# A change to a kernel

A Trainium2 kernel in raw Bass. Each change is traced through the code before it is run; then its result is given, and at the end why.

## The inputs

From the reference program:

~~~python
kernel_name = 'mk_decoder_postln_d1_seqx_r8_2cd312'
~~~

The reference program's inputs, by name, type and shape:

~~~text
x: float32 [16, 256, 128]
ctx_768: float32 [16, 64, 96]
mask_BxS_bk0: bool [16, 256]
L0_attn_Wq: float32 [128, 128]
L0_attn_bq: float32 [128]
L0_attn_Wk: float32 [128, 128]
L0_attn_bk: float32 [128]
L0_attn_Wv: float32 [128, 128]
L0_attn_bv: float32 [128]
L0_attn_gamma: float32 [128]
L0_attn_beta: float32 [128]
L0_xattn_Wq: float32 [128, 128]
L0_xattn_Wkv: float32 [256, 96]
L0_ffn_ln1_w: float32 [2, 128]
L0_ffn_ln1_b: float32 [2, 128]
L0_ffn_ln2_w: float32 [2, 128]
L0_ffn_ln2_b: float32 [2, 128]
L0_ffn_wq: float32 [2, 128, 128]
L0_ffn_wk: float32 [2, 128, 128]
L0_ffn_wv: float32 [2, 128, 128]
L0_ffn_wo: float32 [2, 128, 128]
L0_ffn_bq: float32 [2, 128]
L0_ffn_bk: float32 [2, 128]
L0_ffn_bv: float32 [2, 128]
L0_ffn_bo: float32 [2, 128]
L0_ffn_gate_w: float32 [2, 128, 8]
L0_ffn_gate_b: float32 [2, 8]
L0_ffn_e_w1: float32 [2, 8, 128, 512]
L0_ffn_e_b1: float32 [2, 8, 512]
L0_ffn_e_w2: float32 [2, 8, 512, 128]
L0_ffn_e_b2: float32 [2, 8, 128]
~~~

## The kernel

This version passes the check below. Parts that the changes do not touch are left out, as marked.

~~~python
from contextlib import ExitStack
import numpy as np
import concourse.bass as bass
from concourse import mybir
ALU = mybir.AluOpType
ACT = mybir.ActivationFunctionType
AX = mybir.AxisListType
F32 = mybir.dt.float32
F32R = mybir.dt.float32r
U8 = mybir.dt.uint8
U32 = mybir.dt.uint32
P = 128
B = 16
T = 256
NT = T // P
C = 128
H = 16
DH = C // H
S4 = 4
TC = 64
CC = 96
E = 8
FF = 512
FC = FF // P
K2 = 2
TILES = (K2 * B * T + E * (T - 1)) // T
BIAS_ROWS = (("a_bk", C), ("a_bv", C), ("l0_bv", C), ("l0_bo", C), ("l1_bv", C), ("l1_bo", C), ("m0_b2", E * C))
M0_B2 = sum(width for _, width in BIAS_ROWS[:-1])
WIN = 3
HROWS = WIN * DH
MROW = S4 * HROWS
MREND = MROW + 8
PASSES = B // 2
SCALE = float(DH) ** -0.5
BIG = float(2 ** 32)
HIDE = -1.0e30
# ... lines 37 to 42 stand in the diff
    transpose = -19
    project = -16
# ... lines 45 to 51 stand in the diff
PV_LAG = 2
OUTPUT_SLOTS = {"self": 11, "ffn": 5, "ctx": 7}
PV_GROUPS = {"self": (1, 1, 1, 1, 2, 2, 3, 3, 3, 3, 4, 4), "ctx": (1, 1, 2, 2)}
PV_GROUPS["ffn"] = PV_GROUPS["self"]
SCORE_ROUNDS = [(s, t, u) for s in range(S4) for t, u in ((0, None), (1, 0), (1, 1))]
class Unit:
    def __init__(self, kind, wq, wk, wv, wo=None, bq=None, bk=None, bk2=None, bv2=None, bo2=None, ln_w=None, ln_b=None):
        self.kind, self.n, self.attend, self.groups = kind, ROUNDS[kind], ATTEND[kind], PV_GROUPS[kind]
        self.outputs = self.attend + self.n + PV_LAG
        self.wq, self.wk, self.wv, self.wo = wq, wk, wv, wo
        self.bq, self.bk, self.bk2, self.bv2, self.bo2 = bq, bk, bk2, bv2, bo2
        self.ln_w, self.ln_b = ln_w, ln_b
class Signal:
    def __init__(self, sem, units, per=1):
        self.sem, self.before, total = sem, [], 0
# ... lines 67 to 69 left out
    def at(self, g, n=1):
        return self.before[g] + n
# ... lines 72 to 77 left out
    def sem(self, g):
        return self.sems[g % len(self.sems)]
    def at(self, g):
        return self.value[g]
class Bank:
    def __init__(self, tensor):
        self.tensor, self.sem, self.value = tensor, None, 0
    def take(self, pe):
        if self.sem is not None:
            pe.wait_ge(self.sem, self.value)
    def until(self, sem, value):
        self.sem, self.value = sem, value
# ... lines 90 to 102 left out
def rest(slots):
    for _ in range(slots):
        yield
def decoder(nc, ins, out):
    top = ExitStack()
    with top:
# ... lines 109 to 114 left out
        banks = [top.enter_context(nc.psum_tensor(n, [P, 512], F32))
                 for n in ("scores0", "scores1", "scores2", "weights0", "weights1", "values", "tokens", "mixed")]
        score_banks, weight_banks, OB, tokens, mixed = banks[0:3], banks[3:5], banks[5], banks[6], banks[7]
# ... lines 118 to 121 left out
        windows = [nc.dram_tensor(f"windows{n}", [S4, WIN, DH * S4, 2 * T], F32).ap() for n in range(2)]
        routed_rows = nc.dram_tensor("routed_rows", [E * B * T + T, C], F32).ap()
        expert_rows = nc.dram_tensor("expert_rows", [TILES * T, C], F32).ap()
# ... lines 125 to 129 left out
        max_rows = const("max_rows", [P, 1 + S4])
# ... lines 131 to 136 left out
        Q = [const(f"queries{n}", [P, S4, T], F32R) for n in range(LANES)]
# ... lines 138 to 147 left out
        negmax = [const(f"negmax{n}", [P, NT, S4, S4]) for n in range(2)]
        maxparts = [const(f"maxparts{n}", [P, NT, P], F32R) for n in range(2)]
        M8 = [const(f"maxrows{n}", [S4 * 8, T], F32R) for n in range(2)]
# ... lines 151 to 159 left out
        norms = {n: [const(f"{what}_{n}", [P, NT] + more) for what, more in
                     (("stats", [6]), ("meanvar", [2]), ("vareps", []), ("rstd", []))] for n in ("pre", "post", "last", "route")}
# ... lines 162 to 215 left out
        tile_number, multiples = const("tile_number", [P, TILES]), const("multiples", [P, B])
        upto = const("upto", [P, E, E])
        tile_expert, tile_place = const("tile_expert", [1, TILES], U32), const("tile_place", [1, TILES], U32)
# ... lines 219 to 229 left out
        def ones_against_maxima(dve, n, heads=S4):
            for a in range(heads):
                i = dve.tensor_scalar(K[n][MROW:MREND, 4 * a:4 * a + 4, :],
                                      max_rows[MROW:MREND, 0:1, None].to_broadcast([MREND - MROW, S4, T]),
# ... lines 234 to 236 left out
        with setup_ctx, nc.Block() as block:
            hide_image = setup_ctx.enter_context(nc.sbuf_tensor("hide_image", [P, P], F32))
            max_row_part = setup_ctx.enter_context(nc.sbuf_tensor("max_row_part", [P, S4, 2], F32))
# ... lines 240 to 244 left out
            def _(pool):
# ... lines 246 to 254 left out
                pool.affine_select(out=max_row_part[:], in_=max_row_part[:], compare_op=ALU.not_equal, fill=1.0,
                                   base=-MROW, pattern=[[-1, S4], [-S4, 2]],
# ... lines 257 to 271 left out
                pool.iota(tile_number[:], pattern=[[1, TILES]], base=0, channel_multiplier=0,
# ... lines 273 to 286 left out
            def _(dve):
# ... lines 288 to 294 left out
                dve.tensor_reduce(max_rows[:, 1:1 + S4], max_row_part[:], AX.X, ALU.add).then_inc(sem_setup, 1)
# ... lines 296 to 316 left out
        units = [Unit("self", w["a_wq"], w["a_wk"], w["a_wv"], bq=w["a_bq"], bk2=w["a_bk_parts"], bv2=w["a_bv_parts"])] * B
        units += [Unit("ctx", w["x_wq"], w["x_wk"], w["x_wv"])] * B
        for n in range(2):
            of = lambda name: w[f"l{n}_{name}"]
            units += [Unit("ffn", of("wq"), of("wk"), of("wv"), wo=of("wo"), bq=of("bq"), bk=of("bk"), bv2=of("bv_parts"),
                           bo2=of("bo_parts"), ln_w=of("ln1_w"), ln_b=of("ln1_b"))] * B
        first_slot = []
        for g, U in enumerate(units):
            at = first_slot[g - 1] + units[g - 1].n + (3 if units[g - 1].kind == "ctx" else 0) if g % (3 * B) else 0
            if g % (3 * B):
                last = units[g - 1]
                at = max(at, first_slot[g - 1] + last.attend + last.n - U.attend,
                         first_slot[g - 1] + last.outputs + OUTPUT_SLOTS[last.kind] - U.outputs - 2)
            if g % (3 * B) >= LANES:
                before = units[g - LANES]
                at = max(at, first_slot[g - LANES] + before.attend + before.n - 1 - AT.stack)
# ... lines 333 to 337 left out
        fetched, resid_loaded, stored = transfers("fetched", LANES, 1), transfers("resid_loaded", LANES, 1), transfers("stored", 2, 1)
        windows_stored, stacked = transfers("windows_stored", 2, S4), transfers("stacked", LANES, S4 + 1)
        maxrows_placed = transfers("maxrows_placed", LANES, S4)
        tok_by_dve, tok_by_pool = signal("tok_by_dve", {"self": 1, "ffn": 1}), signal("tok_by_pool", {"ctx": 1})
# ... lines 342 to 346 left out
        maxparts_ready, maxT_ready, maxrows_taken = signal("maxparts_ready"), signal("maxT_ready"), signal("maxrows_taken")
        st_ready, exp_done = signal("st_ready", ROUNDS), signal("exp_done", ROUNDS)
        masked = signal("masked", {"self": 12, "ffn": 12})
        pv_done = signal("pv_done", {kind: groups[-1] for kind, groups in PV_GROUPS.items()})
        o_taken, oT_ready, ao_ready = signal("o_taken"), signal("oT_ready"), signal("ao_ready")
        aoT_ready, aoT_taken, y_ready = (signal(n, {"ffn": 1}) for n in ("aoT_ready", "aoT_taken", "y_ready"))
        res_ready = signal("res_ready")
        norm_var = {"pre": signal("pre_var", {"ffn": 1}), "post": signal("post_var", {"self": 1}),
                    "last": signal("last_var", {"self": 1, "ctx": 1})}
        norm_rstd = {"pre": signal("pre_rstd", {"ffn": 1}), "post": signal("post_rstd", {"self": 1}),
                     "last": signal("last_rstd", {"self": 1, "ctx": 1})}
        norm_var["route"], norm_rstd["route"] = signal("route_var", {"ffn": 1}), signal("route_rstd", {"ffn": 1})
# ... lines 359 to 363 left out
        logits_ready, gap_ready, gate_ready = (by_sequence(n) for n in ("route_logits_ready", "route_gap_ready", "route_gate_ready"))
        mask_ready, ranks_ready, ranks_taken = (by_sequence(n) for n in ("route_mask_ready", "route_ranks_ready", "route_ranks_taken"))
        slots_ready, scattered = by_sequence("slots_ready"), by_sequence("scattered", 2, NT * K2)
        gathered_ready, combined = by_sequence("gathered_ready", LANES, NT * K2), by_sequence("combined")
        def parts_of(g):
            if units[g].kind != "ctx":
# ... lines 370 to 372 left out
        def tok_ready(g):
            made = tok_by_pool if units[g].kind == "ctx" else tok_by_dve
# ... lines 375 to 381 left out
        def ctx_keys(g):
            flat = K[g % LANES][:, 0:S4, :].rearrange("p h t -> p (h t)")
            return flat.rearrange("p (s a k) -> p s a k", s=S4, a=S4)
        def routes(g):
            return 2 * B <= g < 3 * B
# ... lines 387 to 406 left out
        def sp_fetch(sp, g):
# ... lines 408 to 412 left out
            if by is not None:
                sp.wait_ge(stored.sem(by), stored.at(by))
            sp.dma_start(xin[g % LANES][:], src).then_inc(fetched.sem(g), 16)
            yield
        def sp_spread(sp, g):
            n = T + TC if units[g].kind == "ctx" else 2 * T
# ... lines 419 to 422 left out
            for a in range(S4):
# ... lines 424 to 426 left out
        def sp_stack(sp, g):
            n = TC if units[g].kind == "ctx" else T
# ... lines 429 to 433 left out
            src = windows[g % 2].rearrange("a w (d s) t -> (a w d) s t", s=S4)
            sp.dma_start(Q[g % LANES][0:MROW].bitcast(F32), src[:, :, 0:T]).then_inc(stacked.sem(g), 16)
            for a in range(S4):
                rows = slice(a * HROWS, (a + 1) * HROWS)
                keys = ctx_keys(g)[rows, :, a, :] if units[g].kind == "ctx" else K[g % LANES][rows, S4 * a:S4 * a + S4, :]
                sp.dma_start(keys.bitcast(F32), src[rows, :, T:T + n]).then_inc(stacked.sem(g), 16)
            yield
        def sp_maxrows(sp, g):
            sp.wait_ge(maxrows_taken.sem, maxrows_taken.at(g))
            for s in range(S4):
                sp.dma_start(Q[g % LANES][MROW:MREND, s, :].bitcast(F32),
                             M8[g % 2][8 * s:8 * s + 8, :].bitcast(F32)).then_inc(maxrows_placed.sem(g), 16)
# ... lines 446 to 455 left out
        def sp_store(sp, g):
            sp.wait_ge(res_ready.sem, res_ready.at(g))
            sp.dma_start(target(g), res[g % 2][:]).then_inc(stored.sem(g), 16)
            yield
# ... lines 460 to 464 left out
        def sp_clear(sp):
            rows = routed_rows[0:E * B * T].rearrange("(i p n) c -> i p (n c)", p=P, n=4)
            for n in range(E * B * T // 512):
                sp.dma_start(rows[n], zeros[:]).then_inc(sem_rows_cleared, 16)
                yield from rest(2)
# ... lines 470 to 475 left out
        def sp_stages(g):
            U, at = units[g], first_slot[g]
            combined = ((AT.prepare, 2, sp_combined),) if g >= 3 * B else ()
            spread = () if U.kind == "ctx" else ((AT.spread, 1, sp_spread),)
            return combined + spread + ((AT.fetch - (6 if U.kind == "ctx" else 0), 2, sp_fetch), (AT.stack, 1, sp_stack),
                    (U.n + 2, 0, sp_maxrows), (U.attend + 2, 2, sp_resid), (U.outputs + OUTPUT_SLOTS[U.kind] + 1, 2, sp_store))
        def pe_transpose(pe, g):
            X, U = tokens, units[g]
            pe.wait_ge(*tok_ready(g))
            tokens_bank.take(pe)
# ... lines 486 to 491 left out
            tokens_bank.until(src_ready.sem, src_ready.at(g))
            yield
        def pe_project(pe, g):
            X, U, src = tokens, units[g], srcT[g % LANES]
            pe.wait_ge(src_ready.sem, src_ready.at(g))
            tokens_bank.take(pe)
            pe.matmul(X[:, 0:T], U.wq[:], src[:], start=True, stop=True)
            if U.kind == "ctx":
# ... lines 500 to 505 left out
            tokens_bank.until(qk_taken.sem, qk_taken.at(g))
            yield
        def pe_values_in(pe, g):
            X, U, src = tokens, units[g], srcT[g % LANES]
            tokens_bank.take(pe)
            if U.kind == "ctx":
# ... lines 512 to 518 left out
            tokens_bank.until(values_taken.sem, values_taken.at(g))
            yield
        def pe_scores(pe, g):
            U, keys, queries = units[g], K[g % LANES], Q[g % LANES]
            pe.wait_ge(stacked.sem(g), stacked.at(g))
            for r in range(U.n):
                bank = score_banks[scores_ready.at(g, r) % 3]
                if scores_ready.at(g, r) >= 3:
                    pe.wait_ge(max_taken.sem, max_taken.at(g, r - 2))
                if U.kind == "ctx":
                    t = r // 2
                    for k in range(2):
                        s = 2 * (r % 2) + k
                        i = pe.matmul(bank[:, k * 256:(k + 1) * 256], queries[0:MROW, s, t * P:(t + 1) * P],
                                      ctx_keys(g)[0:MROW, s].rearrange("p a k -> p (a k)"), start=True, stop=True)
                else:
                    s, t, u = SCORE_ROUNDS[r]
                    if t == 0:
                        pe.matmul(bank[:], queries[0:MROW, s, 0:P], keys[0:MROW, s::S4, 0:P], start=True, stop=False)
                        i = pe.matmul(bank[:], ident_r[:], hide[:, None, :].to_broadcast([P, 4, P]),
                                      start=False, stop=True)
                    else:
                        pe.matmul(bank[:], queries[0:MROW, s, P:T], keys[0:MROW, 8 * u + s:8 * u + 8:S4, :],
                                  start=True, stop=False)
                        i = pe.matmul(bank[:].rearrange("p (h k) -> p h k", h=2)[:, :, P:T], ident_r[:],
# ... lines 544 to 557 stand in the diff
            pe.wait_ge(maxrows_placed.sem(g), maxrows_placed.at(g))
            for r in range(U.n):
                bank = weight_banks[st_ready.at(g, r) % 2]
                if st_ready.at(g, r) >= 2:
                    pe.wait_ge(exp_done.sem, exp_done.at(g, r - 1))
                if U.kind == "ctx":
                    for k in range(2):
                        i = pe.matmul(bank[:, k * T:(k + 1) * T], ctx_keys(g)[0:MREND, r, 2 * k:2 * k + 2, :].rearrange("p a k -> p (a k)"),
                                      queries[0:MREND, r, :], start=True, stop=True)
                else:
                    pair, j = divmod(r, 6)
                    if j < 4:
                        s = 2 * pair + j // 2
                        for k in range(2):
                            a = 2 * (j % 2) + k
                            i = pe.matmul(bank[:, k * T:(k + 1) * T], keys[0:MREND, S4 * a + s, 0:P],
                                          queries[0:MREND, s, :], start=True, stop=True)
                    else:
                        s = 2 * pair + j - 4
                        for a in range(S4):
                            i = pe.matmul(bank[:, a * P:(a + 1) * P], keys[0:MREND, S4 * a + s, P:T],
# ... lines 579 to 581 left out
        def pe_values(pe, g):
# ... lines 583 to 586 left out
            for r in range(U.n):
                place = lambda r: probs[:, st_ready.at(g, r) % RING]
                if U.kind == "ctx":
# ... lines 590 to 598 left out
                else:
# ... lines 600 to 602 left out
                    if j == 3:
                        for s in (2 * pair, 2 * pair + 1):
                            for a in range(S4):
                                i = pe.matmul(OB[32 * a:32 * a + 32, (s % 2) * T:(s % 2 + 1) * T], values[:, 0, S4 * s + a, :],
# ... lines 607 to 609 left out
                    if j == 5:
                        for s in (2 * pair, 2 * pair + 1):
                            for a in range(S4):
                                i = pe.matmul(OB[32 * a:32 * a + 32, (s % 2) * T + P:(s % 2 + 1) * T], values[:, 1, S4 * s + a, :],
# ... lines 614 to 617 left out
        def pe_outputs(pe, g):
            X, U = mixed, units[g]
            pe.wait_ge(o_taken.sem, o_taken.at(g))
            mixed_bank.take(pe)
# ... lines 622 to 626 left out
            mixed_bank.until(ao_ready.sem, ao_ready.at(g))
            yield from rest(2)
            if U.kind == "ffn":
# ... lines 630 to 633 left out
                yield
                pe.wait_ge(aoT_taken.sem, aoT_taken.at(g))
                for t in range(NT):
                    cols = slice(t * C, (t + 1) * C)
                    pe.matmul(X[:, cols], aoT[:, t * P:(t + 1) * P], U.wo[:], start=True, stop=False)
                    i = pe.matmul(X[:, cols], ones2[:], U.bo2[:], start=False, stop=True)
                i.then_inc(y_ready.sem, 1)
                mixed_bank.until(res_ready.sem, res_ready.at(g))
                yield
        def pe_route(pe, g):
            X, q = tokens, g % B
            pe.wait_ge(routed_ready.sem, routed_ready.at(q))
            tokens_bank.take(pe)
            for t in range(NT):
                i = pe.transpose(X[:, t * P:(t + 1) * P], routed[q % 2][:, t, :], ident[:])
# ... lines 649 to 674 stand in the diff
        def act_source(act, g):
            X, U = tokens, units[g]
            act.wait_ge(transposed.sem, transposed.at(g))
            if g >= LANES and U.kind != "ctx":
                act.wait_ge(values_projected.sem, values_projected.at(g - LANES))
            if U.kind == "self":
                act.copy(keeprows[g % 2][0:2, :], X[0:2, T:2 * T])
            if U.kind == "ffn":
                i = act.activation(srcT[g % LANES][:], X[:, 0:T], ACT.Identity, bias=U.ln_b[:], scale=U.ln_w[:])
            else:
                i = act.copy(srcT[g % LANES][:], X[:, 0:T])
            i.then_inc(src_ready.sem, 1)
            yield
        def act_spread(act, g):
            n = T + TC if units[g].kind == "ctx" else 2 * T
# ... lines 690 to 693 left out
            for a in range(S4):
# ... lines 695 to 697 left out
        def act_project(act, g):
            X, U = tokens, units[g]
# ... lines 700 to 703 left out
            if U.kind == "ctx":
                i = act.copy(QK[:, 0:T + TC], X[:, 0:T + TC])
# ... lines 706 to 713 left out
        def act_values_in(act, g):
            X, U, lane = tokens, units[g], g % LANES
            act.wait_ge(values_projected.sem, values_projected.at(g))
            if g >= LANES:
                act.wait_ge(pv_done.sem, pv_done.at(g - LANES, units[g - LANES].groups[-1]))
            if U.kind == "ctx":
                for k in range(2):
                    rows = slice(k * TC, (k + 1) * TC)
                    i = act.copy(VX[lane][rows, :, 16 * k:16 * k + DH],
                                 X[rows, 0:C].rearrange("p (n k d) -> p n k d", k=2, d=DH)[:, :, k, :])
            else:
                for b in range(2):
                    i = act.activation(V[lane][:, :, 8 * b:8 * b + 8, 16 * b:16 * b + DH],
                                       X[:, 0:NT * C].rearrange("p (n h d) -> p n h d", n=NT, d=DH)[:, :, 8 * b:8 * b + 8, :],
                                       ACT.Relu if U.kind == "self" else ACT.Identity)
            i.then_inc(values_taken.sem, 1)
            yield
        def act_maxima(act, g):
# ... lines 732 to 738 stand in the diff
            for r in range(U.n):
                n = st_ready.at(g, r)
                act.wait_ge(st_ready.sem, n + 1)
                if n >= RING:
                    act.wait_ge(pv_done.sem, round_read[n - RING])
                bias = {}
                if U.kind == "self":
                    bias["bias"] = keybias[:, seq, 0:1] if r % 6 < 4 else keybias[:, seq, 1:2]
                act.activation(probs[:, n % RING], weight_banks[n % 2][:], ACT.Exp, scale=SCALE,
                               **bias).then_inc(exp_done.sem, 1)
                yield
        def act_outputs(act, g):
            U = units[g]
            act.wait_ge(pv_done.sem, pv_done.at(g, U.groups[-1]))
            if g >= 2:
                act.wait_ge(oT_ready.sem, oT_ready.at(g - 2))
            act.copy(O[g % 2][:], OB[:]).then_inc(o_taken.sem, 1)
            yield from rest(4)
            if U.kind == "ffn":
                act.wait_ge(aoT_ready.sem, aoT_ready.at(g))
                if units[g - 1].kind == "ffn":
                    act.wait_ge(y_ready.sem, y_ready.at(g - 1))
                act.copy(aoT[:], mixed[:, 0:T]).then_inc(aoT_taken.sem, 1)
            yield
        def act_route(act, g):
            q = g % B
            act.wait_ge(route_transposed.sem, route_transposed.at(q))
            if q:
                act.wait_ge(logits_ready.sem, logits_ready.at(q - 1))
            act.activation(routedT[:], tokens[:, 0:T], ACT.Identity, bias=w["m0_lnb"][:], scale=w["m0_lnw"][:]).then_inc(route_src.sem, 1)
            yield from rest(5)
            act.wait_ge(gap_ready.sem, gap_ready.at(q))
            act.activation(route_tanh[:, q], route_diff[:], ACT.Tanh, scale=0.5).then_inc(gate_ready.sem, 1)
# ... lines 772 to 780 stand in the diff
            for t in range(NT):
                i = dve.bn_stats(stats[:, t, :], z[:, t, :])
            step(i)
            stats_done = dve_steps[0]
            yield
            dve.wait_ge(dve_step, stats_done)
            for t in range(NT):
                i = dve.bn_aggr(meanvar[:, t, :], stats[:, t, :])
            step(i)
            settle(dve)
            dve.tensor_scalar(vareps[:], meanvar[:, :, 1], eps, None, ALU.add).then_inc(norm_var[which].sem, 1)
            yield
            if weight is not None:
                for t in range(NT):
                    i = dve.scalar_tensor_tensor(normed[:, t, :], z[:, t, :], meanvar[:, t, 0:1], weight[:],
                                                 ALU.subtract, ALU.mult)
# ... lines 797 to 804 left out
        def dve_relay(dve, g):
# ... lines 806 to 808 left out
            step(dve.memset(K[n][0:MREND, 0:S4, :].bitcast(F32), 0.0))
            settle(dve)
            if units[g].kind == "ctx":
                for a in range(S4):
                    i = dve.tensor_scalar(ctx_keys(g)[MROW:MREND, :, a, :],
                                          max_rows[MROW:MREND, 0:1, None].to_broadcast([MREND - MROW, S4, TC]),
# ... lines 815 to 819 left out
        def dve_prepare(dve, g):
            U, x, seq = units[g], xin[g % LANES], g % B
            if U.kind == "ctx":
# ... lines 823 to 836 left out
            if U.kind == "ffn":
                yield from norm_begin(dve, "pre", g, x, 1e-5)
# ... lines 839 to 848 left out
            yield from rest(1 if U.kind == "ffn" else 2)
            if g >= 2:
                dve.wait_ge(transposed.sem, transposed.at(g - 2))
            if U.kind == "ffn":
# ... lines 853 to 859 left out
        def dve_split(dve, g):
            U = units[g]
            dve.wait_ge(qk_taken.sem, qk_taken.at(g))
            alone = U.kind != "ctx" or units[g - 1].kind != "ctx"
# ... lines 864 to 869 left out
            n = T + TC if U.kind == "ctx" else 2 * T
# ... lines 871 to 873 left out
            if U.kind == "ctx":
# ... lines 875 to 882 left out
        def dve_scores(dve, g):
            U, most = units[g], negmax[g % 2]
            for r in range(U.n):
                n = scores_ready.at(g, r)
                dve.wait_ge(scores_ready.sem, n + 1)
                bank = score_banks[n % 3]
                if U.kind == "ctx":
                    t, s = r // 2, 2 * (r % 2)
                    i = dve.tensor_reduce(most[:, t, s:s + 2, :], bank[:].rearrange("p (s a k) -> p s a k", s=2, a=S4),
                                          AX.X, ALU.max, negate=True)
                else:
                    s, t, u = SCORE_ROUNDS[r]
                    heads = slice(0, 4) if t == 0 else slice(2 * u, 2 * u + 2)
                    i = dve.tensor_reduce(most[:, t, s, heads], bank[:].rearrange("p (a k) -> p a k", k=P * (t + 1)),
# ... lines 897 to 902 left out
            parts = maxparts[g % 2][:, :, 0:8 * S4].rearrange("p t (s h a) -> p t s h a", s=S4, h=2)
# ... lines 904 to 908 left out
        def dve_outputs(dve, g):
            U, X, ao, to, seq = units[g], mixed, AO[g % 2], res[g % 2], g % B
# ... lines 911 to 918 left out
            if g >= 2 and units[g - 2].kind == "ffn":
# ... lines 920 to 923 left out
            for t in range(NT):
                if U.kind == "ctx":
# ... lines 926 to 939 left out
            if g >= 2:
                dve.wait_ge(stored.sem(g - 2), stored.at(g - 2))
            if routes(g - 2):
                dve.wait_ge(routed_ready.sem, routed_ready.at((g - 2) % B))
            if U.kind == "self":
# ... lines 945 to 953 left out
                yield from norm_begin(dve, "post", g, to, 1e-8, weight=w["a_gamma"])
# ... lines 955 to 961 left out
                step(i)
            if U.kind == "ctx":
                dve.wait_ge(ao_ready.sem, ao_ready.at(g))
                step(dve.tensor_tensor(normed[:], ao[:], resid[g % LANES][:], ALU.add))
            if U.kind != "ffn":
                summed = dve_steps[0]
                yield
                dve.wait_ge(dve_step, summed)
                yield from norm_begin(dve, "last", g, normed, 1e-5)
                yield
                norm_end(dve, "last", g, normed, to).then_inc(res_ready.sem, 1)
            else:
                yield from rest(2)
                dve.wait_ge(y_ready.sem, y_ready.at(g))
                dve.tensor_tensor(to[:], resid[g % LANES][:], X[:, 0:NT * C].rearrange("p (t c) -> p t c", t=NT),
# ... lines 977 to 989 stand in the diff
            settle(dve)
            for t in range(NT):
                i = dve.max(route_top[:, t, :], route_logits[:, t, :])
            step(i)
            settle(dve)
            if q:
                dve.wait_ge(gate_ready.sem, gate_ready.at(q - 1))
            dve.tensor_tensor(route_diff[:], route_top[:, :, 0], route_top[:, :, 1], ALU.subtract).then_inc(gap_ready.sem, 1)
            for t in range(NT):
                i = dve.max_index(route_index[:, t, :], route_top[:, t, :], route_logits[:, t, :])
            step(i)
            settle(dve)
            step(dve.tensor_copy(chosen_e[:, q], route_index[:, :, 0:K2]))
            settle(dve)
            step(dve.tensor_tensor(hot[:], number[:, None, None, :].to_broadcast([P, NT, K2, E]),
# ... lines 1005 to 1007 left out
            yield from rest(3)
# ... lines 1009 to 1012 left out
            dve.tensor_tensor(taken[:], taken[:], X[:, NT * E:(NT + 1) * E], ALU.add).then_inc(ranks_taken.sem, 1)
# ... lines 1014 to 1021 left out
        def dve_stages(g):
            U = units[g]
            relay = ((AT.stack, 0, dve_relay),) if g in relaid else ()
            if routes(g):
                relay += ((U.outputs + 6, 2, dve_route),)
            return relay + ((AT.prepare - (1 if g >= 3 * B else 0), 2, dve_prepare), (AT.split, 1, dve_split), (0, 0, dve_scores),
                    (U.outputs + 1, 2, dve_outputs))
# ... lines 1029 to 1047 left out
        def pool_copy_high(pool, g):
            n = T + TC if units[g].kind == "ctx" else 2 * T
# ... lines 1050 to 1058 left out
            yield
        def pool_pre(pool, g):
            yield from pool_norm(pool, "pre", g)
        def pool_post(pool, g):
            yield from pool_norm(pool, "post", g)
        def pool_last(pool, g):
            yield from pool_norm(pool, "last", g)
        def pool_route(pool, g):
            q, (stats, meanvar, vareps, rstd) = g % B, norms["route"]
            yield from pool_norm(pool, "route", g)
            pool.wait_ge(norm_rstd["route"].sem, norm_rstd["route"].at(g))
            if q >= 2:
                pool.wait_ge(scattered.sem(q - 2), scattered.at(q - 2))
                pool.wait_ge(route_transposed.sem, route_transposed.at(q - 2))
            for t in range(NT):
# ... lines 1074 to 1080 stand in the diff
            for t in range(NT):
                for k in range(K2):
                    pool.indirect_dma_start(routed_rows[:, :], bass.IndirectOffsetOnAxis(ap=slot_index[q % 2][:, t, k:k + 1], axis=0),
                                            routed[q % 2][:, t, :], None).then_inc(scattered.sem(q), 16)
                    yield
        def pool_gather(pool, g):
            q = g % B
            if q >= LANES:
                pool.wait_ge(combined.sem, combined.at(q - LANES))
            for t in range(NT):
                for k in range(K2):
                    pool.indirect_dma_start(gathered[g % LANES][:, t, k, :], None, expert_rows[:, :],
                                            bass.IndirectOffsetOnAxis(ap=y_index[:, q, t, k:k + 1], axis=0)).then_inc(gathered_ready.sem(q), 16)
                    yield
        def pool_stages(g):
            U = units[g]
            side = ()
# ... lines 1098 to 1104 stand in the diff
                return side + ((AT.prepare + 1, 1, pool_pre), (AT.split, 1, pool_copy_high), (U.attend, 0, pool_attend))
            return ((AT.split, 1, pool_copy_high), (U.attend, 0, pool_attend), (U.outputs + 5, 1, pool_post),
                    (U.outputs + 9, 1, pool_last))
        def attention(items, extra=()):
            def emit(eng, stages, more=()):
                interleave([(first_slot[g] + at, rank, stage(eng, g)) for g in items for at, rank, stage in stages(g)] + list(more))
            with nc.Block() as block:
                @block.sync
                def _(sp):
                    emit(sp, sp_stages, [(0, 3, stage(sp)) for stage in extra])
                    for g in items[-2:]:
                        sp.wait_ge(stored.sem(g), stored.at(g))
                    sp.wait_ge(sem_late_dma, 16 * len(late))
                @block.tensor
                def _(pe):
                    emit(pe, pe_stages)
                @block.scalar
                def _(act):
                    emit(act, act_stages)
                @block.vector
                def _(dve):
                    emit(dve, dve_stages)
                @block.gpsimd
                def _(pool):
                    emit(pool, pool_stages)
        tokens_bank, mixed_bank = Bank(tokens), Bank(mixed)
        attention(range(3 * B), extra=[sp_late, sp_clear])
        def token_experts():
            WEIGHTS = 6
            hidden_banks, y_banks, token_banks = banks[0:3], banks[3:5], banks[5:7]
            lnw, lnb = w["m0_lnw"], w["m0_lnb"]
            one = [None] * TILES
# ... lines 1137 to 1140 left out
            rows_loaded, weights_loaded, stored = transfers("rows_loaded", LANES), transfers("weights_loaded", WEIGHTS, 4), transfers("stored", LANES)
            transposed, src_ready = signal("transposed"), signal("src_ready")
            hidden_ready, gelu_done, y_ready, y_taken = signal("hidden_ready", 2), signal("gelu_done", 2), signal("y_ready"), signal("y_taken")
# ... lines 1144 to 1146 left out
            y_of = [flat[:, LANES * FC * T + n * NT * C:LANES * FC * T + (n + 1) * NT * C] for n in range(LANES)]
# ... lines 1148 to 1153 left out
            results = expert_rows.rearrange("(b p n) c -> b p (n c)", p=P, n=NT)
# ... lines 1155 to 1160 left out
            past = flat[0:1, own:own + TILES * E].rearrange("p (j e) -> p j e", j=TILES)
            which, skipped = (flat[0:1, own + TILES * E + n * TILES:own + TILES * E + (n + 1) * TILES] for n in range(2))
            pairs = B * NT * K2
            flat = flat[:, own + (E + 2) * TILES:]
            moved = flat[:, 0:pairs * E].rearrange("p (j e) -> p j e", j=pairs)
            shifted = flat[:, pairs * E:pairs * E + pairs]
            def sp_rows(sp, j):
                b = sp.value_load(tile_place[0:1, j:j + 1], min_val=0, max_val=E * B)
                if j >= LANES:
                    sp.wait_ge(transposed.sem, transposed.at(j - LANES))
                sp.dma_start(xin[j % LANES][:].rearrange("p n c -> p (n c)"),
                             blocks[bass.ds(b, 1)].rearrange("o p f -> p (o f)")).then_inc(rows_loaded.sem(j), 16)
                yield
            def sp_weights(sp, j):
                lane = j % WEIGHTS
                e = sp.value_load(tile_expert[0:1, j:j + 1], min_val=0, max_val=E - 1)
                if j >= WEIGHTS:
                    sp.wait_ge(y_taken.sem, y_taken.at(j - WEIGHTS))
                sp.dma_start(hidden_w[lane], ins["m0_w1"][bass.ds(e, 1)].rearrange("o p f -> p (o f)")).then_inc(weights_loaded.sem(j), 16)
                sp.dma_start(hidden_b[lane], ins["m0_b1"][:, bass.ds(e, 1), :].rearrange("p o c -> p (o c)")).then_inc(weights_loaded.sem(j), 16)
# ... lines 1181 to 1189 stand in the diff
                pe.wait_ge(rows_loaded.sem(j), rows_loaded.at(j))
                if j >= 2:
                    pe.wait_ge(src_ready.sem, src_ready.at(j - 2))
                for t in range(NT):
                    i = pe.transpose(bank[:, t * P:(t + 1) * P], xin[j % LANES][:, t, :], ident[:])
                i.then_inc(transposed.sem, 1)
                yield
            def pe_hidden(pe, j):
                pe.wait_ge(src_ready.sem, src_ready.at(j))
                pe.wait_ge(weights_loaded.sem(j), weights_loaded.at(j))
                for half in range(2):
                    n = hidden_ready.at(j, half)
                    if n >= 3:
                        pe.wait_ge(gelu_done.sem, n - 2)
                    for k in range(2):
# ... lines 1205 to 1209 left out
            def pe_out(pe, j):
                y = y_banks[j % 2]
                if j >= 2:
                    pe.wait_ge(y_taken.sem, y_taken.at(j - 2))
# ... lines 1214 to 1222 left out
            def act_rows(act, j):
# ... lines 1224 to 1228 left out
            def act_hidden(act, j):
# ... lines 1230 to 1240 left out
            def dve_out(dve, j):
                dve.wait_ge(y_ready.sem, y_ready.at(j))
                if j >= LANES:
                    dve.wait_ge(stored.sem(j - LANES), stored.at(j - LANES))
                dve.tensor_tensor(y_of[j % LANES].rearrange("p (t c) -> p t c", t=NT),
                                  y_banks[j % 2][:, 0:NT * C].rearrange("p (t c) -> p t c", t=NT),
                                  out_b[j % WEIGHTS][:, None, :].to_broadcast([P, NT, C]), ALU.add).then_inc(y_taken.sem, 1)
                yield
            def dve_table(dve):
# ... lines 1250 to 1261 left out
                done(dve.tensor_tensor(past, tile_number[0:1, :, None].to_broadcast([1, TILES, E]),
                                       ends[0:1, None, :].to_broadcast([1, TILES, E]), ALU.is_ge))
# ... lines 1264 to 1267 left out
                done(dve.tensor_tensor(past, past, short[0:1, None, :].to_broadcast([1, TILES, E]), ALU.mult))
# ... lines 1269 to 1271 left out
                dve.tensor_copy(tile_place[:], skipped).then_inc(table_ready, 1)
                done(dve.tensor_tensor(shift, ends, tiles, ALU.subtract))
                done(dve.scalar_tensor_tensor(shift, shift, float(T), region[:], ALU.mult, ALU.subtract))
                e_of, s_of = (x[:].rearrange("p b t k -> p (b t k)") for x in (chosen_e, slot))
                done(dve.tensor_tensor(moved, number[:, None, :].to_broadcast([P, pairs, E]),
                                       e_of[:, :, None].to_broadcast([P, pairs, E]), ALU.is_equal))
                done(dve.tensor_tensor(moved, moved, shift[:, None, :].to_broadcast([P, pairs, E]), ALU.mult))
                done(dve.tensor_reduce(shifted, moved, AX.X, ALU.add))
                done(dve.tensor_tensor(y_index[:].rearrange("p b t k -> p (b t k)"), shifted, s_of, ALU.add))
                done(dve.tensor_scalar(gates[:, :, :, 0], route_tanh[:], 0.5, 0.5, ALU.mult, ALU.add))
                done(dve.tensor_scalar(gates[:, :, :, 1], route_tanh[:], -0.5, 0.5, ALU.mult, ALU.add))
            def emit(eng, *stages):
                interleave([(2 * j + at, rank, stage(eng, j)) for j in range(TILES) for at, rank, stage in stages])
            with nc.Block() as block:
                @block.sync
                def _(sp):
# ... lines 1288 to 1302 stand in the diff
                    emit(dve, (5, 0, dve_out))
        token_experts()
        attention(range(3 * B, 4 * B))
        def sequence_experts():
            gw, gb, lnw, lnb = (w[n] for n in ("m1_gw", "m1_gb", "m1_lnw", "m1_lnb"))
            hidden_banks, y_banks, tokens, gate_bank = banks[0:3], banks[3:5], banks[5], banks[6]
            one = [None] * B
            def signal(name, per=1):
                return Signal(semaphore("expert_" + name), one, per)
            def transfers(name, lanes_of, per):
                return LaneSignal([semaphore(f"expert_{name}{n}") for n in range(lanes_of)], one, per)
            fetched, base_loaded, weights_loaded = transfers("fetched", LANES, 1), transfers("base_loaded", LANES, 2), transfers("weights_loaded", LANES, 4 * K2)
            stored = transfers("stored", 2, 1)
            tok_ready, transposed, src_ready, logits_ready = (signal(n) for n in ("tok_ready", "transposed", "src_ready", "logits_ready"))
            diff_ready, chosen, halves_ready, weights_ready, spread_ready, cw_ready = (
                signal(n) for n in ("diff_ready", "chosen", "halves_ready", "weights_ready", "spread_ready", "cw_ready"))
            hidden_ready, gelu_done, y_ready = (signal(n, 2 * K2) for n in ("hidden_ready", "gelu_done", "y_ready"))
            base_ready, y_taken, res_ready = signal("base_ready"), signal("y_taken", K2), signal("res_ready")
# ... lines 1321 to 1342 left out
            def sp_weights(sp, q):
# ... lines 1344 to 1356 left out
            def sp_store(sp, q):
                sp.wait_ge(res_ready.sem, res_ready.at(q))
                sp.dma_start(out[q].rearrange("(n t) c -> t n c", t=P), res[q % 2][:]).then_inc(stored.sem(q), 16)
                yield
            def pe_gate(pe, q):
# ... lines 1362 to 1364 left out
                for t in range(NT):
                    i = pe.transpose(tokens[:, t * P:(t + 1) * P], tok[q % 2][:, t, :], ident[:])
# ... lines 1367 to 1372 left out
                yield from rest(3)
# ... lines 1374 to 1390 left out
            def pe_out(pe, q):
                lane = q % LANES
                for r in range(2 * K2):
                    e, t = divmod(r, 2)
                    if t == 0:
                        if q:
                            pe.wait_ge(y_taken.sem, y_taken.at(q - 1, e + 1))
# ... lines 1398 to 1403 left out
            def act_gate(act, q):
# ... lines 1405 to 1409 left out
                act.activation(srcT[q % LANES][:], tokens[:, 0:T], ACT.Identity, bias=lnb[:], scale=lnw[:],
                               accum_out=hsum[q % 2][:]).then_inc(src_ready.sem, 1)
                yield from rest(2)
# ... lines 1413 to 1415 left out
            def act_hidden(act, q):
# ... lines 1417 to 1448 left out
            def dve_gate(dve, q):
# ... lines 1450 to 1460 left out
                yield from rest(2)
# ... lines 1462 to 1472 left out
                yield from rest(2)
# ... lines 1474 to 1480 left out
                if q >= LANES:
                    dve.wait_ge(y_taken.sem, y_taken.at(q - LANES, K2))
# ... lines 1483 to 1485 left out
            def dve_out(dve, q):
# ... lines 1487 to 1490 left out
                for e in range(K2):
                    dve.wait_ge(y_ready.sem, y_ready.at(q, 2 * e + 2))
                    i = dve.scalar_tensor_tensor(total, y_banks[e][:, 0:NT * C], cw2[lane][:, e:e + 1], total, ALU.mult, ALU.add)
                    i.then_inc(y_taken.sem, 1)
                    yield from rest(2 - e)
                    dve.wait_ge(y_taken.sem, y_taken.at(q, e + 1))
# ... lines 1497 to 1502 left out
                if q >= 2:
                    dve.wait_ge(stored.sem(q - 2), stored.at(q - 2))
# ... lines 1505 to 1531 left out
            def emit(eng, *stages):
                interleave([(4 * q + at, rank, stage(eng, q)) for q in range(B) for at, rank, stage in stages])
            with nc.Block() as block:
                @block.sync
                def _(sp):
                    emit(sp, (-14, 1, sp_fetch), (-5, 0, sp_weights), (-1, 1, sp_base), (12, 2, sp_store))
                    for q in range(B - 2, B):
                        sp.wait_ge(stored.sem(q), stored.at(q))
                @block.tensor
                def _(pe):
                    emit(pe, (0, 0, pe_hidden), (3, 1, pe_out), (-8, 2, pe_gate))
                @block.scalar
                def _(act):
                    emit(act, (0, 0, act_hidden), (-8, 1, act_gate))
                @block.vector
                def _(dve):
                    emit(dve, (4, 0, dve_out), (-12, 1, dve_gate))
                @block.gpsimd
                def _(pool):
                    emit(pool, (-11, 0, pool_first), (8, 0, pool_last), (2, 1, pool_base))
        sequence_experts()
def _by_lane(a):
    return a.reshape(a.shape[:-1] + (S4, S4, DH)).swapaxes(-3, -2).swapaxes(-2, -1).reshape(a.shape)
# ... lines 1555 to 1584 left out
def kernel(**inputs):
    import concourse.bacc as _bacc
    from concourse.bass_utils import run_bass_kernel_spmd as _run
# ... lines 1588 to 1594 left out
    return r.results[0]["out"]
~~~

## The check

Each version is built for the chip and then run in the instruction-level simulator with its race detector on. The run must end, and the outputs must be finite and agree with the reference within bounds. A version can fail by a data race, a semaphore race, a deadlock, NaN or inf, wrong values, a read of memory that it has not written, or a refusal by the build. The simulator fills memory that was never written with NaN and refuses most reads of bytes that still belong to an earlier tile.

## Change 1, to the kernel above

~~~diff
--- before.py
+++ after.py
@@ -37,6 +37,7 @@
 LANES = 3
 RING = 12
 class AT:
+    gather = -37
     fetch = -29
     prepare = -23
     normalise = -21
@@ -45,7 +46,7 @@
     split = -15
     spread = -14
     stack = -8
-    values_in = {"self": 2, "ffn": 2, "ctx": 0}
+    values_in = {"self": 3, "ffn": 3, "ctx": 0}
 ROUNDS = {"self": 12, "ffn": 12, "ctx": 4}
 SLOTS = {"self": 12, "ffn": 12, "ctx": 7}
 ATTEND = {"self": 17, "ffn": 17, "ctx": 10}
@@ -544,14 +545,17 @@
                                       hide[:, None, :].to_broadcast([P, 2, P]), start=False, stop=True)
                 i.then_inc(scores_ready.sem, 1)
                 yield
+        def maxima_bank(g):
+            return mixed_bank if units[g].kind == "ctx" else tokens_bank
         def pe_maxima(pe, g):
-            X = mixed
+            bank = maxima_bank(g)
+            X = bank.tensor
             pe.wait_ge(maxparts_ready.sem, maxparts_ready.at(g))
-            mixed_bank.take(pe)
+            bank.take(pe)
             for t in range(NT):
                 i = pe.matmul(X[:, t * P:(t + 1) * P], maxparts[g % 2][:, t, :], ident_r[:], start=True, stop=True)
             i.then_inc(maxT_ready.sem, 1)
-            mixed_bank.until(maxrows_taken.sem, maxrows_taken.at(g))
+            bank.until(maxrows_taken.sem, maxrows_taken.at(g))
             yield
         def pe_attend(pe, g):
             U, keys, queries = units[g], K[g % LANES], Q[g % LANES]
@@ -649,26 +653,27 @@
             i.then_inc(route_transposed.sem, 1)
             tokens_bank.until(route_src.sem, route_src.at(q))
             yield from rest(4)
+            X = mixed
             pe.wait_ge(route_src.sem, route_src.at(q))
-            tokens_bank.take(pe)
+            mixed_bank.take(pe)
             for t in range(NT):
                 i = pe.matmul(X[:, t * E:(t + 1) * E], routedT[:, t * P:(t + 1) * P], w["m0_gw"][:], start=True, stop=True)
             i.then_inc(logits_ready.sem, 1)
-            tokens_bank.until(gap_ready.sem, gap_ready.at(q))
+            mixed_bank.until(gap_ready.sem, gap_ready.at(q))
             yield from rest(3)
             pe.wait_ge(mask_ready.sem, mask_ready.at(q))
-            tokens_bank.take(pe)
+            mixed_bank.take(pe)
             mask = route_mask[q % 2]
             pe.matmul(X[:, 0:E], earlier[:], mask[:, 0], start=True, stop=True)
             pe.matmul(X[:, E:2 * E], earlier[:], mask[:, 1], start=True, stop=False)
             pe.matmul(X[:, E:2 * E], ones[:], mask[:, 0], start=False, stop=True)
             pe.matmul(X[:, 2 * E:3 * E], ones[:], mask[:, 0], start=True, stop=False)
             pe.matmul(X[:, 2 * E:3 * E], ones[:], mask[:, 1], start=False, stop=True).then_inc(ranks_ready.sem, 1)
-            tokens_bank.until(ranks_taken.sem, ranks_taken.at(q))
+            mixed_bank.until(ranks_taken.sem, ranks_taken.at(q))
             yield
         def pe_stages(g):
             U = units[g]
-            route = ((U.outputs + 11, 3, pe_route),) if routes(g) else ()
+            route = ((U.outputs + 15, 3, pe_route),) if routes(g) else ()
             return route + ((AT.transpose, 3, pe_transpose), (AT.project, 3, pe_project), (AT.values_in[U.kind], 3, pe_values_in),
                     (0, 0, pe_scores), (U.n + 1, 2, pe_maxima), (U.attend, 1, pe_attend),
                     (U.attend + PV_LAG, 2, pe_values), (U.outputs + 1, 3, pe_outputs))
@@ -732,7 +737,7 @@
             act.wait_ge(maxT_ready.sem, maxT_ready.at(g))
             if g >= 2:
                 act.wait_ge(maxrows_placed.sem(g - 2), maxrows_placed.at(g - 2))
-            act.copy(M8[g % 2][:], mixed[0:S4 * 8, 0:T]).then_inc(maxrows_taken.sem, 1)
+            act.copy(M8[g % 2][:], maxima_bank(g).tensor[0:S4 * 8, 0:T]).then_inc(maxrows_taken.sem, 1)
             yield
         def act_attend(act, g):
             U, seq = units[g], g % B
@@ -772,9 +777,8 @@
             yield
         def act_stages(g):
             U = units[g]
-            route = ((U.outputs + 12, 1, act_route),) if routes(g) else ()
-            spread = ((AT.spread + 1, 2, act_spread),) if U.kind == "ctx" else ()
-            return route + spread + ((AT.transpose, 1, act_source), (AT.project, 1, act_project), (AT.values_in[U.kind], 1, act_values_in),
+            route = ((U.outputs + 16, 1, act_route),) if routes(g) else ()
+            return route + ((AT.transpose, 1, act_source), (AT.project, 1, act_project), (AT.values_in[U.kind], 1, act_values_in),
                     (U.n + 1, 1, act_maxima), (U.attend, 0, act_attend), (U.outputs - 1, 1, act_outputs))
         def norm_begin(dve, which, g, z, eps, weight=None):
             stats, meanvar, vareps, rstd = norms[which]
@@ -977,13 +981,13 @@
                                   ALU.add).then_inc(res_ready.sem, 1)
             yield
         def dve_route(dve, g):
-            X, q = tokens, g % B
+            X, q = mixed, g % B
             hot, mask = route_hot, route_mask[q % 2]
             dve.wait_ge(res_ready.sem, res_ready.at(g))
             if q:
                 dve.wait_ge(routed_ready.sem, routed_ready.at(q - 1))
             yield from norm_begin(dve, "route", g, res[g % 2], 1e-5)
-            yield from rest(8)
+            yield from rest(12)
             dve.wait_ge(logits_ready.sem, logits_ready.at(q))
             step(dve.tensor_tensor(route_logits[:], X[:, 0:NT * E].rearrange("p (t e) -> p t e", t=NT),
                                    w["m0_gb"][:, None, :].to_broadcast([P, NT, E]), ALU.add))
@@ -1074,7 +1078,7 @@
                 i = pool.tensor_scalar(routed[q % 2][:, t, :], res[g % 2][:, t, :], meanvar[:, t, 0:1], rstd[:, t:t + 1],
                                        ALU.subtract, ALU.mult)
             i.then_inc(routed_ready.sem, 1)
-            yield from rest(13)
+            yield from rest(17)
             pool.wait_ge(slots_ready.sem, slots_ready.at(q))
             if q == 0:
                 pool.wait_ge(sem_rows_cleared, 16 * (E * B * T // 512 + 1))
@@ -1098,7 +1102,7 @@
             if routes(g):
                 side = ((U.outputs + 7, 1, pool_route),)
             if g >= 3 * B:
-                side = ((AT.fetch, 1, pool_gather),)
+                side = ((AT.gather, 1, pool_gather),)
             if U.kind == "ctx":
                 return ((AT.normalise - 6, 1, pool_prepare), (AT.split, 1, pool_copy_high), (U.outputs + 5, 1, pool_last))
             if U.kind == "ffn":
@@ -1181,9 +1185,9 @@
                 sp.dma_start(out_w[lane], ins["m0_w2"][bass.ds(e, 1)].rearrange("o p c n -> p (o c) n")).then_inc(weights_loaded.sem(j), 16)
                 sp.dma_start(out_b[lane], biases_out[bass.ds(e, 1)].to_broadcast([P, C])).then_inc(weights_loaded.sem(j), 16)
                 yield
-            def sp_store(sp, j):
-                sp.wait_ge(y_taken.sem, y_taken.at(j))
-                sp.dma_start(results[j], y_of[j % LANES]).then_inc(stored.sem(j), 16)
+            def act_store(act, j):
+                act.wait_ge(y_taken.sem, y_taken.at(j))
+                act.dma_start(results[j], y_of[j % LANES]).then_inc(stored.sem(j), 16)
                 yield
             def pe_rows(pe, j):
                 bank = token_banks[j % 2]
@@ -1288,15 +1292,15 @@
                     for q in range(B - 2, B):
                         sp.wait_ge(scattered.sem(q), scattered.at(q))
                     sp.wait_ge(table_ready, 1)
-                    emit(sp, (-9, 0, sp_rows), (-8, 1, sp_weights), (7, 2, sp_store))
-                    for j in range(TILES - LANES, TILES):
-                        sp.wait_ge(stored.sem(j), stored.at(j))
+                    emit(sp, (-9, 0, sp_rows), (-8, 1, sp_weights))
                 @block.tensor
                 def _(pe):
                     emit(pe, (-4, 2, pe_rows), (0, 0, pe_hidden), (3, 1, pe_out))
                 @block.scalar
                 def _(act):
-                    emit(act, (-3, 1, act_rows), (0, 0, act_hidden))
+                    emit(act, (-3, 1, act_rows), (0, 0, act_hidden), (6, 2, act_store))
+                    for j in range(TILES - LANES, TILES):
+                        act.wait_ge(stored.sem(j), stored.at(j))
                 @block.vector
                 def _(dve):
                     dve_table(dve)
~~~

### Trace

1. The hunks in order:
 - `AT.gather = -37` is added. `values_in` for self and ffn goes from 2 to 3.
 - `pe_maxima` uses `maxima_bank(g)`: bank `mixed` for ctx, bank `tokens` for self and ffn.
 - `pe_route` moves the logits and rank matmuls from `tokens` to `mixed`. Its slot goes from outputs+11 to +15.
 - `act_maxima` reads the bank named by `maxima_bank(g)`.
 - `act_stages` moves `act_route` to outputs+16 and drops the `act_spread` entry for ctx.
 - `dve_route` uses `X = mixed` and rests 12 instead of 8.
 - `pool_route` rests 17 instead of 13.
 - `pool_gather` moves from `AT.fetch` to `AT.gather`.
 - `sp_store` of `token_experts` becomes `act_store`, and its final waits on `stored` go to the scalar engine.

2. Maxima in `tokens`: does the PE order agree with the ACT order? For self, `first_slot` steps by at least 12 (`units[g-1].n`). The other printed bounds give 0, and 30+11-30-2 = 9; the lane bound is 3 units back plus 17+12-1+8 = 36. (`AT.stack` is -8, so `- AT.stack` inside `... - 1 - AT.stack` adds 8.) With 36 over three units, the step is 12 from the printed lines.
 The users of `tokens` from slot 12g on are:
 - maxima(g) at 12g+13
 - values_in(g+1) at 12g+15
 - transpose(g+3) at 12g+36-19 = 12g+17
 - project(g+3) at 12g+20
 ACT has its readers at the same slots: `(U.n + 1, 1, act_maxima)`, `AT.values_in`, `AT.transpose`, `AT.project`. Each `take` waits for the preceding reader, and `bank.until(maxrows_taken.sem, maxrows_taken.at(g))` covers the new one. The Trainium skill's page on PSUM asks for guarding by bank, and this does it. The cyclic order is consistent, so no wait points forward.

3. Maxima operand shape: `tokens` is [P, 512] F32, like `mixed`. The matmuls write columns 0..255 with `start=True, stop=True`, one per 128 columns, and nothing accumulates across them. ACT reads `[0:32, 0:256]`. This closes at `tensor[0:S4 * 8, 0:T]`.

4. The removed `act_spread`: who now writes `windows` for a ctx unit? `sp_stages` is unchanged and reads `spread = () if U.kind == "ctx" else ((AT.spread, 1, sp_spread),)`. SP therefore issues no spread for g = 16..31. Before the change the ACT line `((AT.spread + 1, 2, act_spread),) if U.kind == "ctx" else ()` did that. It is gone and `return route + ((AT.transpose, ...` names no spread.
 Could the pool side have taken over? For ctx `pool_stages` returns `pool_prepare`, `pool_copy_high`, `pool_last`, the same three as before, and the hunk there alters only the gather. The PE list has none, and the DVE list (`dve_relay`, `dve_prepare`, `dve_split`, `dve_scores`, `dve_outputs`) is unchanged too. Functions that already ran before the change did not duplicate the spread, since the semaphore counts S4 transfers per unit and `act_spread` loops `for a in range(S4)`.

5. Count for `windows_stored`: it is `transfers("windows_stored", 2, S4)`, two lanes, four DMAs per unit for every kind, 16 per DMA. Units 0, 2, ..., 14 are on lane 0: 8 units times 64 gives 512. For g = 16 the table expects 512+64 = 576. Units 1, 3, ..., 15 on lane 1 give 512, and g = 17 expects 576. After the change nothing raises lane 0 beyond 512 before g = 32, the first ffn unit.

6. Who waits on it? `sp_stack(16)` reads `windows[0]` by `src = windows[g % 2].rearrange(...)` and fills Q and K of lane 16 % 3 = 1. The lines at its head (429-433) are left out. As the passing code reads through DRAM what another queue (ACT) had written, and per the Trainium skill's page on DMA only the completion semaphore orders two DMAs, a wait for `windows_stored.at(g)` has to stand there in a version that passes the race detector. SP then waits for 576 while the semaphore stays at 512.

7. Can a later instruction free it? SP executes its own stream in order, so `sp_spread(32)` stands behind the blocked `sp_stack(16)` and never issues. PE reaches `pe.wait_ge(stacked.sem(g), stacked.at(g))` in `pe_scores(16)` and needs the five stack DMAs of that unit. It blocks, then ACT, DVE and Pool stop at their waits. No engine can progress. If the hidden lines had no such wait, `sp_stack(16)` would load the windows of unit 14, and the ctx result would be wrong values. The count in step 5 makes the hang the first candidate.

8. Does anything fail before g = 16? In self units the changes are the maxima bank and `values_in` at 3. `act_values_in` at the same slot, rank 1, precedes `pe_outputs` work on another bank. `pe_attend` starts at 17 and `pe_values` at 19, well after slot 3. That closes with `pe.wait_ge` chains kept intact.

9. Route on `mixed`: for ffn `outputs` = 17+12+2 = 31. `pe_outputs` starts at 32 and its second half is near slots 34 and 35; modulo 12 these are 8 and 10 to 11. Route starts at 46, its logits about 50, its ranks about 53; modulo 12 these are 2 and 5. DVE rests were moved by the same 4, as were ACT and Pool. `mixed_bank.until(gap_ready...)` follows the DVE read of the logits, and `ranks_taken` follows the read of column block `NT * E`. No cycle shows. This part is not reached if step 7 holds.

10. Gather at -37: it still waits for `combined.at(q - LANES)`, and DVE's `sp_combined`/prepare partner of unit g-3 lies about 36 slots earlier. No inversion shows.

11. `act_store`: y_taken(j) comes from `dve_out` at slot 2j+5, whose y_ready needs `pe_out` at 2j+3 and the gelu of j at slot 2j. ACT issues its store at 2j+6, after that gelu. A DMA from ACT is HWDGE and legal by the skill's DMA page. `dve_out` waits `stored.at(j - LANES)`, issued at 2j, before 2j+5. It closes, and the final waits went to `act.wait_ge(stored.sem(j), stored.at(j))`.

12. Weighing: the bank moves, the gather and the store close. The dropped ctx spread leaves `windows_stored` 64 short at unit 16, on every schedule. The forecast is a hang of `sp_stack(16)`, with wrong values as the lesser alternative.

Verdict before the run: it deadlocks (chance of passing: 4 in 100).

### Result

The version deadlocked.

~~~text
DeadlockException: Deadlock detected!
simulate(): machine quiescent with 22 timeline(s) still parked — deadlock:
  core 0 I-10889: parked on SemWait { wait: SyncWait { sync_type: semaphore, id: 114, ant_name: Some("windows_stored0"), wait_mode: sem_ge_imm, wait_value: Some(576), wait_reg: None }, receive_overhead_ns: 7 }
  core 0 I-13582: parked on SemWait { wait: SyncWait { sync_type: semaphore, id: 128, ant_name: Some("high_ready"), wait_mode: sem_ge_imm, wait_value: Some(19), wait_reg: None }, receive_overhead_ns: 35 }
[cut]
~~~

## Trying a fix

Step 4 found it: the ctx entry for `act_spread` is gone from `act_stages`, and SP has none. The park on `windows_stored0` for 576 is step 5's count for unit 16, 64 above 512. Restoring the entry supplies those four DMAs through the path that passed.

~~~diff
--- before.py
+++ after.py
@@ -779,5 +779,6 @@
             U = units[g]
             route = ((U.outputs + 16, 1, act_route),) if routes(g) else ()
-            return route + ((AT.transpose, 1, act_source), (AT.project, 1, act_project), (AT.values_in[U.kind], 1, act_values_in),
+            spread = ((AT.spread + 1, 2, act_spread),) if U.kind == "ctx" else ()
+            return route + spread + ((AT.transpose, 1, act_source), (AT.project, 1, act_project), (AT.values_in[U.kind], 1, act_values_in),
                     (U.n + 1, 1, act_maxima), (U.attend, 0, act_attend), (U.outputs - 1, 1, act_outputs))
         def norm_begin(dve, which, g, z, eps, weight=None):
~~~

Unit 16 again sends four window DMAs of 16, so `windows_stored0` can reach 576, and unit 17 does the same on lane 1. The ctx slots are those of the passing version. The remaining risk is that the hang hid a fault in the moved route, the earlier gather or `act_store`. Their printed bank waits and slots keep a consistent order, so a pass is likely. Chance of passing: 87 in 100.

The patched version passed the check.

The run confirms that the ctx spread was the missing stage and that the rest of the change, with it back, gets through the simulator's check; the patched version was not run on a chip. The patch cures the fault, since it restores the window data as well as the increments. It gives up one part of the change, taking the ctx spread off the scalar engine. No hunk was tested alone, so none is proven singly.

## Why change 1 failed

The deciding rule comes from the code and the message: a stage removed from one engine's list needs its increments, and the data they announce, supplied elsewhere as long as a later stage waits for them. Before the change the scalar engine's ctx entry did that for units 16 to 31. A chip would hang too (not run), since the next instructions that could raise the semaphore to the awaited value, those of `sp_spread(32)`, stand behind the blocked `sp_stack(16)` in SP's own stream.

The trace in hindsight. The forecast of a hang was right, and steps 4 and 5 decided it.

Step 2 is false in "the other printed bounds give 0, and 30+11-30-2 = 9": the first is 17+12-17 = 12, and `outputs` is 31, so the second is 31+11-31-2 = 9. The step of 12 stands.

Step 10 is false in "DVE's `sp_combined`": `sp_combined` is listed in `sp_stages`, an SP stage. Its "about 36 slots earlier" does not hold against the gather either: at a step of 12, unit g-3 has `sp_combined` at -59 and `dve_prepare` at -60, which is 22 and 23 slots before -37.

Step 6 inferred a wait in left-out lines 429-433. The message shows such a wait parked, but names no function, so its place there is likely, not shown. Step 10 also rested on lines not printed.

The patched version keeps the bank moves, the later route, the earlier gather and `act_store`, so the doubts about them are settled for the simulator only.

To carry over. When a change drops a stage from one engine's list, check that another engine's list issues that stage for the same kind of unit. If none does, compare the increments left with the value that the semaphore's table still expects at the first such unit.
